# A change to a kernel

A Trainium2 kernel in raw Bass. Each change is traced through the code before it is run; then its result is given, and at the end why.

## The inputs

From the reference program:

~~~python
kernel_name = 'mk_recurrent_d1_jaxref_r4_699e76'
~~~

The reference program's inputs, by name, type and shape:

~~~text
L0_attn_x: float32 [4, 512, 512]
L0_attn_wq: float32 [2048, 512]
L0_attn_wk: float32 [512, 512]
L0_attn_wv: float32 [512, 512]
L0_attn_wo: float32 [512, 2048]
L0_ffn_gate_w: float32 [512, 1536]
L0_ffn_up_w: float32 [512, 1536]
L0_ffn_down_w: float32 [1536, 512]
L0_ffn_gate_scale: float32 [1536]
L0_ffn_up_scale: float32 [1536]
L0_ffn_down_scale: float32 [512]
~~~

## The kernel

This version passes the check below. Parts that the changes do not touch are left out, as marked.

~~~python
from contextlib import ExitStack
import concourse.bass as bass
from concourse import mybir
F32 = mybir.dt.float32
F32R = mybir.dt.float32r
I32 = mybir.dt.int32
ALU = mybir.AluOpType
ACT = mybir.ActivationFunctionType
P = 128
NB, S, D = 4, 512, 512
H, HKV, DH = 16, 4, 128
FF = 1536
EPS = 1e-5
KT = D // P
TT = S // P
MT = FF // P
NG = HKV
HG = H // HKV
PT = 2 + HG
ROT = DH // 2
BLOCKS = [(i, j) for i in range(TT) for j in range(i + 1)]
NBL = len(BLOCKS)
# ... lines 23 to 28 stand in the diff
F8_SCALE = 1.5 * 2.0**20
F8_FLOOR = 1.5 * 2.0**14
def attention_mlp_kernel(nc, x_nat, x_t, attn_w, out_w, mlp_w, scales, rope_tab, decay_tab, ident_in, out):
    ctx = ExitStack()
    with ctx:
        sem = lambda name: ctx.enter_context(nc.semaphore(name))
        def sb(name, shape, dt=F32, scope=ctx):
            return scope.enter_context(nc.sbuf_tensor(name, shape, dt))
        xn_dram = nc.dram_tensor("xn_split", (NB, P, 2, KT, S), F32, kind="Internal").ap()
        g_dram = nc.dram_tensor("mlp_gate", (KT, P, NB * S), F32, kind="Internal").ap()
# ... lines 39 to 61 stand in the diff
        mv = sb("mv", [P, TT, 2], scope=mlp)
        rs = sb("rs", [P, 6, TT], scope=mlp)
        rstd = sb("rstd", [P, NB, TT], scope=mlp)
        nmr = sb("nmr", [P, NB, TT], scope=mlp)
        mlp.close()
# ... lines 67 to 91 stand in the diff
                return xn0[:, part, k, :]
            return xn123[:, tb - 1, part, k, :]
        x_in = [sem("x_in0"), sem("x_in1")]; w_in = [sem("w_in0"), sem("w_in1")]; const_in = sem("const_in"); ident_sem = sem("ident_sem")
        stats_d = sem("stats_d"); var_d = sem("var_d"); pow_c = sem("pow_c"); pow_d = sem("pow_d"); newton = sem("newton")
        rstd_d = sem("rstd_d")
        normed = sem("normed"); ln_t = sem("ln_t"); ln_hi = sem("ln_hi"); ln_lo = sem("ln_lo")
        k_exp = sem("k_exp"); k_made = sem("k_made"); k_added = sem("k_added"); w_ready = sem("w_ready")
        gu_done = sem("gu_done"); silu_d = sem("silu_d"); f_d = sem("f_d"); f_hi = sem("f_hi"); f_lo = sem("f_lo")
        down_d = sem("down_d"); gate_d = sem("gate_d"); gate_out = [sem("gate_out0"), sem("gate_out1")]; xn_out = sem("xn_out")
        aw_in = sem("aw_in"); aw_hi = sem("aw_hi"); aw_lo = sem("aw_lo")
# ... lines 102 to 114 stand in the diff
                with eng.Fori(0, NB - 1) as b:
                    step(g * NB + b, g, b, b + 1, False, False, False)
                step(g * NB + (NB - 1), g, NB - 1, 0, True, False, False)
            g = NG - 1
            group_start(g)
            with eng.Fori(0, NB - 1) as b:
# ... lines 121 to 123 left out
        def _(sp):
            def load_x(tb):
                sp.dma_start(x_sb[:, tb % 2], x_nat[tb]).then_inc(x_in[tb % 2], 16)
            def load_w(m):
                if m >= 2:
                    sp.wait_ge(w_ready, m - 1)
                half = 3 * KT * P
                sp.dma_start(stage[:, (m % 2) * half:(m % 2 + 1) * half], mlp_w[m]).then_inc(w_in[m % 2], 16)
            def spill_xn(tb):
                sp.wait_ge(ln_lo, TT * (tb + 1))
                src = xn0[:] if tb == 0 else xn123[:, tb - 1]
                sp.dma_start(xn_dram[tb], src.bitcast(F32)).then_inc(xn_out, 16)
            load_x(0)
            sp.dma_start(ident[:], ident_in).then_inc(ident_sem, 16)
            load_w(0)
# ... lines 139 to 152 stand in the diff
            spill_xn(3)
            def load_aw(g):
                sp.dma_start(stage[:], attn_w[g]).then_inc(aw_in, 16)
            def store_gates(tb):
                for d in range(KT):
# ... lines 158 to 168 stand in the diff
            sp.wait_ge(xn_out, 16 * NB)
            for parity in range(2):
                sp.wait_ge(gate_out[parity], 8 * KT * NB)
            def group_start(g):
                if isinstance(g, int) and g == NG - 1:
                    return
                sp.wait_ge(ow_lo, g * HG + HG)
                sp.dma_start(stage[:], attn_w[g + 1]).then_inc(aw_in, 16)
            def step(n, g, b, b_next, edge, final, last):
                if not last:
                    sp.wait_ge(proj_d, n * PT + PT)
                    sp.dma_start(xn0[:].bitcast(F32), xn_dram[b_next]).then_inc(xn_in, 16)
                if edge:
                    sp.wait_ge(decayed, n * NBL + NBL)
                    sp.dma_start(decay[:], decay_tab[g + 1]).then_inc(decay_in, 16)
                    sp.wait_ge(aw_lo, g * PT + 2 * PT)
                    sp.dma_start(stage[:, 0:HG * D], out_w[g + 1]).then_inc(ow_in, 16)
                if final:
                    def load_fin(u):
                        sp.dma_start(fin_in[:, u % 2, 0, :], x_t[u, :, bass.ts(b, S)]).then_inc(fin_ld[u % 2], 16)
                        sp.dma_start(fin_in[:, u % 2, 1, :], g_dram[u, :, bass.ts(b, S)]).then_inc(fin_ld[u % 2], 16)
                    load_fin(0)
                    load_fin(1)
                    for u in range(KT):
                        sp.wait_ge(fin_d, b * KT + u + 1)
                        sp.dma_start(out[u, :, bass.ts(b, S)], fin[:, u % 2, :]).then_inc(stored[u % 2], 16)
                        if u + 2 < KT:
                            load_fin(u + 2)
            run_steps(sp, group_start, step)
            for parity in range(2):
                sp.wait_ge(stored[parity], 8 * KT * NB)
        @block.scalar
        def _(act):
# ... lines 202 to 216 stand in the diff
                    act.wait_ge(f_d, tb * MT + m - 1)
                act.activation(sg[:, m % 2, :], gu_ps[(2 * m) % 3][:], ACT.Silu,
# ... lines 219 to 236 stand in the diff
                norm(TT + m)
# ... lines 238 to 244 stand in the diff
            def ow_split_hi(g):
                act.wait_ge(ow_in, g * 16 + 16)
                for h in range(HG):
                    act.copy(ow[:, 0, h, :], stage[:, bass.ts(h, D)]).then_inc(ow_hi, 1)
            act.wait_ge(w_ready, MT)
            act.wait_ge(ln_t, NB * TT)
            for t in range(PT):
                aw_split_hi(0, t)
            with act.Fori(1, NB) as tb:
# ... lines 254 to 263 stand in the diff
                act.wait_ge(qk_sum, n * QK + r + 1)
# ... lines 265 to 271 stand in the diff
                    act.wait_ge(vt_d, n)
                act.copy(vt_sb[:], proj_ps[1][:]).then_inc(vt_copied, 1)
            def v_round(n):
                act.wait_ge(vt_d, n + 1)
# ... lines 276 to 289 stand in the diff
                    act.wait_ge(out_d, n * KT)
                act.copy(o_r[:, 0, :, bass.ts(i, P)],
                         o_ps[i % 2][:].rearrange("p (h c) -> p h c", h=HG)).then_inc(o_hi, 1)
            def score_round(n, t):
                act.wait_ge(decayed, n * NBL + t + 1)
                if t >= SRING:
                    act.wait_ge(pv_d, n * NBL + t - SRING + 1)
                elif t == 0:
# ... lines 298 to 319 stand in the diff
        def _(dve):
            def mean_var(tb):
                dve.wait_ge(x_in[tb % 2], 16 * (tb // 2 + 1))
                if tb >= 1:
                    dve.wait_ge(rstd_d, tb)
                for j in range(TT):
                    dve.bn_stats(stats[:, j, :], x_sb[:, tb % 2, j, :]).then_inc(stats_d, 1)
# ... lines 327 to 330 left out
                dve.tensor_scalar(rs[:, 0, :], mv[:, :, 1], EPS, None, ALU.add).then_inc(var_d, 1)
            def inv_std(tb):
                dve.wait_ge(pow_d, tb + 1)
                c = 9 * tb + 4
                dve.tensor_tensor(rs[:, 3, :], rs[:, 2, :], rs[:, 2, :], ALU.mult).then_inc(newton, 1)
                dve.wait_ge(newton, c + 1)
                dve.tensor_tensor(rs[:, 4, :], rs[:, 3, :], rs[:, 0, :], ALU.mult).then_inc(newton, 1)
                dve.wait_ge(newton, c + 2)
                dve.tensor_scalar(rs[:, 5, :], rs[:, 4, :], -0.5, 1.5, ALU.mult, ALU.add).then_inc(newton, 1)
                dve.wait_ge(newton, c + 3)
                dve.tensor_tensor(rstd[:, tb, :], rs[:, 5, :], rs[:, 2, :], ALU.mult).then_inc(newton, 1)
                dve.wait_ge(newton, c + 4)
                dve.tensor_tensor(rs[:, 3, :], mv[:, :, 0], rstd[:, tb, :], ALU.mult).then_inc(newton, 1)
                dve.wait_ge(newton, c + 5)
                dve.tensor_scalar(nmr[:, tb, :], rs[:, 3, :], -1.0, None, ALU.mult).then_inc(rstd_d, 1)
            def norm_lo(i):
                tb, j = divmod(i, TT)
                dve.wait_ge(ln_hi, i + 1)
# ... lines 349 to 371 stand in the diff
                dve.wait_ge(silu_d, tb * MT + m + 1)
                if m >= 2 or not (isinstance(tb, int) and tb == 0):
                    dve.wait_ge(f_lo, tb * MT + m - 1)
                dve.scalar_tensor_tensor(out=fz[:, m % 2, :], in0=gu_ps[(2 * m + 1) % 3][:],
# ... lines 376 to 400 stand in the diff
                dve.wait_ge(aw_hi, g * PT + t + 1)
                dve.tensor_tensor(aw[:, 1, t, :, :],
                                  stage[:, bass.ts(t, KT * P)].rearrange("p (k c) -> p k c", k=KT),
                                  aw[:, 0, t, :, :].bitcast(F32), ALU.subtract).then_inc(aw_lo, 1)
            def ow_split_lo(g):
                for h in range(HG):
                    dve.wait_ge(ow_hi, g * HG + h + 1)
                    dve.tensor_tensor(ow[:, 1, h, :], stage[:, bass.ts(h, D)],
                                      ow[:, 0, h, :].bitcast(F32), ALU.subtract).then_inc(ow_lo, 1)
            for t in range(PT):
                aw_split_lo(0, t)
            with dve.Fori(1, NB) as tb:
# ... lines 413 to 446 stand in the diff
                if t >= TRING:
                    dve.wait_ge(s_lo, n * NBL + t - TRING + 1)
                elif t == 0:
                    if_later(dve, n, lambda: dve.wait_ge(s_lo, n * NBL))
                dve.tensor_tensor(s_sb[:, t % TRING, :, :], sc_ps[t % TRING][:].rearrange("p (h c) -> p h c", h=HG),
                                  decay[:, i - j, :, :], ALU.mult).then_inc(decayed, 1)
            def o_rest(n, i):
                dve.wait_ge(o_hi, n * TT + i + 1)
                dve.tensor_tensor(o_r[:, 1, :, bass.ts(i, P)], o_ps[i % 2][:].rearrange("p (h c) -> p h c", h=HG),
# ... lines 456 to 462 stand in the diff
                dve.wait_ge(fin_ld[u % 2], b * 64 + (u // 2 + 1) * 32)
                dve.tensor_tensor(fin_in[:, u % 2, 1, :], acc[:, b, u, :], fin_in[:, u % 2, 1, :],
                                  ALU.mult).then_inc(fin_p, 1)
                dve.wait_ge(fin_p, b * KT + u + 1)
                if u >= 2:
                    dve.wait_ge(stored[u % 2], (b * (KT // 2) + u // 2) * 16)
                else:
                    if_later(dve, b, lambda: dve.wait_ge(stored[u % 2], b * (KT // 2) * 16))
# ... lines 471 to 481 stand in the diff
                if not last:
                    rotate(n + 1, 0)
                for i in range(TT):
# ... lines 485 to 499 stand in the diff
            run_steps(dve, lambda g: None, step)
        @block.gpsimd
        def _(pool):
            pool.memset(rs[:, 1, :], -0.5).then_inc(pow_c, 1)
            pool.wait_ge(pow_c, 1)
            def power(tb):
                pool.wait_ge(var_d, tb + 1)
                if tb >= 1:
                    pool.wait_ge(rstd_d, tb)
                pool.tensor_tensor(rs[:, 2, :], rs[:, 0, :], rs[:, 1, :], ALU.pow).then_inc(pow_d, 1)
            half = 3 * KT * P
# ... lines 511 to 520 stand in the diff
            power(1)
            w_add(1)
            for m in range(MT):
                if m + 2 < MT:
                    w_add(m + 2)
                if m % TT == 1 and m // TT + 2 < NB:
                    power(m // TT + 2)
                fuse_rest(0, m)
            with pool.Fori(1, NB) as tb:
# ... lines 530 to 562 stand in the diff
            def products(dst, pairs, start=True, stop=True):
                for x, (a, b) in enumerate(pairs):
                    last = pe.matmul(dst, a, b, start=start and x == 0, stop=stop and x == len(pairs) - 1)
# ... lines 566 to 575 stand in the diff
                first = isinstance(tb, int) and tb == 0
                if not first or q >= 3:
                    was = q - 3
                    pe.wait_ge(f_d if was % 2 else silu_d, tb * MT + was // 2 + 1)
                products(gu_ps[q % 3][:], [(gu_w[:, m, s, k, :], xn_tb(tb, part, k))
# ... lines 581 to 590 stand in the diff
            for i in range(TT):
                ln_transpose(i)
            pe.wait_ge(ln_lo, TT)
            for m in range(MT):
                pe.wait_ge(w_ready, m + 1)
# ... lines 596 to 612 stand in the diff
                if g_edge is not None:
# ... lines 614 to 628 stand in the diff
                    pe.wait_ge(v_lo, n)
                for j in range(TT):
                    last = pe.transpose(vt_ps[:, bass.ts(j, P)], vt_sb[:, bass.ts(j, P)], ident[:])
                last.then_inc(vt_d, 1)
            def projections(n, g_edge=None, skip_first=False):
                for tile in range(skip_first, PT):
                    project(n, tile, g_edge)
                    if tile == 3:
                        transpose_v(n)
            def scores(n, t):
                i, j = BLOCKS[t]
                if t >= TRING:
# ... lines 641 to 647 stand in the diff
                i, j = BLOCKS[t]
                if t == 0:
                    pe.wait_ge(v_lo, n + 1)
                if j == 0:
                    if i >= 2:
                        pe.wait_ge(o_lo, n * TT + i - 1)
                    elif i == 0:
                        if_later(pe, n, lambda: pe.wait_ge(o_lo, n * TT))
                pe.wait_ge(s_lo, n * NBL + t + 1)
# ... lines 657 to 671 stand in the diff
                        project(n + 1, 0, g_edge)
                    if t >= LAG:
                        times_v(n, t - LAG)
                if not last:
                    projections(n + 1, g_edge, skip_first=True)
# ... lines 677 to 687 stand in the diff
        wait()
def _constants():
    import numpy as np
    f = np.float32
    inv = f(1.0) / np.power(f(10000.0), np.arange(0, DH, 2, dtype=f) / f(DH)).astype(f)
    angle = (np.arange(S, dtype=f)[:, None] * inv[None, :]).astype(f).T.astype(np.float64)
    cos, sin = np.cos(angle), np.sin(angle)
    rope = np.stack([np.concatenate([cos, cos]), np.concatenate([-sin, sin])], axis=1).astype(f)
# ... lines 696 to 699 left out
    decay = table.reshape(NG, HG, P, TT, P).transpose(0, 2, 3, 1, 4).astype(f)
    return rope, np.ascontiguousarray(decay), np.eye(P, dtype=f)
def kernel(L0_attn_x, L0_attn_wq, L0_attn_wk, L0_attn_wv, L0_attn_wo, L0_ffn_gate_w, L0_ffn_up_w, L0_ffn_down_w,
# ... lines 703 to 708 left out
    x_nat = c(x.reshape(NB, TT, P, D).transpose(0, 2, 1, 3))
    x_t = c(x.reshape(NB * S, KT, P).transpose(1, 2, 0))
    wq = np.asarray(L0_attn_wq).reshape(NG, HG, DH, KT, P)
    wk = np.asarray(L0_attn_wk).reshape(NG, 1, DH, KT, P)
    wv = np.asarray(L0_attn_wv).reshape(NG, 1, DH, KT, P)
    attn_w = c(np.concatenate([wk, wv, wq], axis=1).transpose(0, 4, 1, 3, 2).reshape(NG, P, PT * KT * P))
    out_w = c(np.asarray(L0_attn_wo).reshape(D, NG, HG, P).transpose(1, 3, 2, 0).reshape(NG, P, HG * D))
# ... lines 716 to 720 left out
    rope, decay, ident = _constants()
    arrays = {"x_nat": x_nat, "x_t": x_t, "attn_w": attn_w, "out_w": out_w, "mlp_w": mlp_w, "scales": scales,
              "rope": rope, "decay": decay, "ident": ident}
    nc = bacc.Bacc("TRN2", target_bir_lowering=False, num_devices=1)
    args = [nc.dram_tensor(f"in_{k}", a.shape, F32, kind="ExternalInput").ap() for k, a in arrays.items()]
    out = nc.dram_tensor("out_t", (KT, P, NB * S), F32, kind="ExternalOutput").ap()
# ... lines 727 to 729 left out
    return got.reshape(D, NB, S).transpose(1, 2, 0)
~~~

## The check

Each version is built for the chip and then run in the instruction-level simulator with its race detector on. The run must end, and the outputs must be finite and agree with the reference within bounds. A version can fail by a data race, a semaphore race, a deadlock, NaN or inf, wrong values, a read of memory that it has not written, or a refusal by the build. The simulator fills memory that was never written with NaN and refuses most reads of bytes that still belong to an earlier tile.

## Change 1, to the kernel above

~~~diff
--- before.py
+++ after.py
@@ -23,6 +23,10 @@
 LAST = [max(t for t, (i, _) in enumerate(BLOCKS) if i == q) for q in range(TT)]
 LAG = 3
 SRING = 4
+HEAD = 3
+RRING = 3
+FLAG = 2
+FRING = FLAG + 1
 TRING = 3
 QK = 1 + HG
 EXP_MASK = 0x7F800000
@@ -39,23 +43,21 @@
         ident = sb("ident", [P, P])
         xn0 = sb("xn0", [P, 2, KT, S], F32R)
         stage = sb("stage", [P, PT * KT * P])
-        base = nc.sbuf_base
         early = ExitStack()
         x_sb = sb("x_sb", [P, 2, TT, D], scope=early)
-        xn_sb = sb("xn_sb", [P, 2, D], scope=early)
-        magic = sb("magic", [P, 3 * KT * P], scope=early)
-        nc_top_early = nc.sbuf_base
+        magic = sb("magic", [P, 2, 3 * KT * P], scope=early)
+        early_end = nc.sbuf_base
         early.close()
         aw = sb("aw", [P, 2, PT, KT, P], F32R)
-        pad = nc_top_early - nc.sbuf_base
-        if pad > 0:
-            sb("pad", [P, pad // 4])
+        rope = sb("rope", [P, 2, S])
+        assert nc.sbuf_base <= early_end
+        sb("rest_of_early", [P, max(early_end - nc.sbuf_base, 4) // 4])
         mlp = ExitStack()
         xn123 = sb("xn123", [P, NB - 1, 2, KT, S], F32R, scope=mlp)
         gu_w = sb("gu_w", [P, MT, 3, KT, P], F32R, scope=mlp)
         sg = sb("sg", [P, 2, S], scope=mlp)
         fz = sb("fz", [P, 2, S], scope=mlp)
-        fsplit = sb("fsplit", [P, 3, 2, S], F32R, scope=mlp)
+        fsplit = sb("fsplit", [P, FRING, 2, S], F32R, scope=mlp)
         gout = sb("gout", [P, 2, S], scope=mlp)
         scale_sb = sb("scale_sb", [P, 2 * MT + KT], scope=mlp)
         stats = sb("stats", [P, TT, 6], scope=mlp)
@@ -67,25 +69,24 @@
         q_r = sb("q_r", [P, 2, HG, S], F32R)
         k_r = sb("k_r", [P, 2, S], F32R)
         v_r = sb("v_r", [P, 2, TT, DH], F32R)
-        rot1 = sb("rot1", [P, 2, S])
-        rot2 = sb("rot2", [P, 2, S])
+        ow = sb("ow", [P, 2, HG, D], F32R)
+        s_sb = sb("s_sb", [P, TRING, HG, P])
         vt_sb = sb("vt_sb", [P, S])
-        rope = sb("rope", [P, 2, S])
-        ow = sb("ow", [P, 2, HG, D], F32R)
+        acc = sb("acc", [P, NB, KT, S])
         o_r = sb("o_r", [P, 2, HG, S], F32R)
-        s_sb = sb("s_sb", [P, TRING, HG, P])
         s_r = sb("s_r", [P, SRING, 2, HG, P], F32R)
         decay = sb("decay", [P, TT, HG, P])
-        acc = sb("acc", [P, NB, KT, S])
+        rot1 = sb("rot1", [P, RRING, S])
+        rot2 = sb("rot2", [P, RRING, S])
         fin_in = sb("fin_in", [P, 2, 2, S])
         fin = sb("fin", [P, 2, S])
         bank = [ctx.enter_context(nc.psum_tensor(f"bank{i}", [P, 512], F32)) for i in range(8)]
         down_ps = bank[0:4]
         gu_ps = bank[4:7]
-        ln_ps = bank[7]
         sc_ps = bank[0:3]
         o_ps = [bank[3], bank[6]]
-        proj_ps = bank[4:6]
+        proj_ps = [bank[4], bank[5], bank[0], bank[1], bank[2], bank[4]]
+        out_ps = [bank[5], bank[0], bank[4], bank[5]]
         vt_ps = bank[7]
         def xn_tb(tb, part, k):
             if isinstance(tb, int) and tb == 0:
@@ -102,13 +103,15 @@
         ow_in = sem("ow_in"); ow_hi = sem("ow_hi"); ow_lo = sem("ow_lo")
         rope_in = sem("rope_in"); decay_in = sem("decay_in"); xn_in = sem("xn_in")
         zeroed = sem("zeroed")
-        proj_d = sem("proj_d"); rot_d = sem("rot_d"); qk_sum = sem("qk_sum"); qk_hi = sem("qk_hi"); qk_lo = sem("qk_lo")
+        proj_d = sem("proj_d"); turned = sem("turned"); rot_d = sem("rot_d"); qk_sum = sem("qk_sum"); qk_hi = sem("qk_hi"); qk_lo = sem("qk_lo")
         vt_copied = sem("vt_copied"); vt_d = sem("vt_d"); v_hi = sem("v_hi"); v_lo = sem("v_lo")
         score_d = sem("score_d"); decayed = sem("decayed"); s_hi = sem("s_hi"); s_lo = sem("s_lo")
         pv_d = sem("pv_d"); o_hi = sem("o_hi"); o_lo = sem("o_lo")
         out_d = sem("out_d"); acc_d = sem("acc_d")
         fin_ld = [sem("fin_ld0"), sem("fin_ld1")]; fin_p = sem("fin_p"); fin_d = sem("fin_d"); stored = [sem("stored0"), sem("stored1")]
         block = ctx.enter_context(nc.Block())
+        def ln_ps(i):
+            return down_ps[i] if i < TT else bank[7]
         def run_steps(eng, group_start, step):
             with eng.Fori(0, NG - 1) as g:
                 group_start(g)
@@ -139,14 +142,16 @@
             load_w(1)
             load_x(1)
             sp.dma_start(scale_sb[:], scales).then_inc(const_in, 16)
-            spill_xn(0)
-            sp.wait_ge(normed, TT)
+            sp.wait_ge(ln_t, TT)
             load_x(2)
             for m in range(2, MT):
                 load_w(m)
-                if m == 6:
-                    sp.wait_ge(normed, 2 * TT)
+                if m == 2:
+                    spill_xn(0)
+                if m == 5:
+                    sp.wait_ge(ln_t, 2 * TT)
                     load_x(3)
+                if m == 7:
                     spill_xn(1)
                 if m == 10:
                     spill_xn(2)
@@ -158,11 +163,13 @@
                     sp.wait_ge(gate_d, tb * KT + d + 1)
                     sp.dma_start(g_dram[d, :, bass.ts(tb, S)], gout[:, d % 2, :]).then_inc(gate_out[d % 2], 16)
             sp.wait_ge(w_ready, MT)
+            sp.wait_ge(ln_t, NB * TT)
             load_aw(0)
+            sp.dma_start(rope[:], rope_tab).then_inc(rope_in, 16)
             store_gates(0)
             with sp.Fori(1, NB) as tb:
                 store_gates(tb)
-            sp.dma_start(rope[:], rope_tab).then_inc(rope_in, 16)
+            sp.wait_ge(down_d, NB * MT)
             sp.dma_start(decay[:], decay_tab[0]).then_inc(decay_in, 16)
             sp.wait_ge(aw_lo, PT)
             sp.dma_start(stage[:, 0:HG * D], out_w[0]).then_inc(ow_in, 16)
@@ -202,15 +209,13 @@
             def norm(i):
                 tb, j = divmod(i, TT)
                 act.wait_ge(rstd_d, tb + 1)
-                if i >= 2:
-                    act.wait_ge(ln_t, i - 1)
-                act.activation(xn_sb[:, i % 2, :], x_sb[:, tb % 2, j, :], ACT.Identity,
+                act.activation(x_sb[:, tb % 2, j, :], x_sb[:, tb % 2, j, :], ACT.Identity,
                                bias=nmr[:, tb, j:j + 1], scale=rstd[:, tb, j:j + 1]).then_inc(normed, 1)
             def norm_hi(i):
                 tb, j = divmod(i, TT)
                 act.wait_ge(ln_t, i + 1)
                 dst = xn0[:, 0, :, bass.ts(j, P)] if tb == 0 else xn123[:, tb - 1, 0, :, bass.ts(j, P)]
-                act.copy(dst, ln_ps[:].rearrange("p (k c) -> p k c", k=KT)).then_inc(ln_hi, 1)
+                act.copy(dst, ln_ps(i)[:].rearrange("p (k c) -> p k c", k=KT)).then_inc(ln_hi, 1)
             def silu_gate(tb, m):
                 act.wait_ge(gu_done, tb * (2 * MT) + 2 * m + 1)
                 if m >= 2 or not (isinstance(tb, int) and tb == 0):
@@ -219,18 +224,18 @@
                                scale=scale_sb[:, m:m + 1]).then_inc(silu_d, 1)
             def fuse_hi(tb, m):
                 act.wait_ge(f_d, tb * MT + m + 1)
-                if m >= 3 or not (isinstance(tb, int) and tb == 0):
-                    act.wait_ge(down_d, tb * MT + m - 2)
-                act.copy(fsplit[:, m % 3, 0, :], fz[:, m % 2, :]).then_inc(f_hi, 1)
+                if m >= FRING or not (isinstance(tb, int) and tb == 0):
+                    act.wait_ge(down_d, tb * MT + m - FRING + 1)
+                act.copy(fsplit[:, m % FRING, 0, :], fz[:, m % 2, :]).then_inc(f_hi, 1)
             def gates(tb):
                 act.wait_ge(down_d, tb * MT + MT)
                 for d in range(KT):
-                    if d >= 2 or not (isinstance(tb, int) and tb == 0):
-                        act.wait_ge(gate_out[d % 2], (tb * (KT // 2) + d // 2) * 16)
+                    act.wait_ge(gate_out[d % 2], (tb * (KT // 2) + d // 2 + 1) * 16)
                     act.activation(gout[:, d % 2, :], down_ps[d][:], ACT.Silu,
                                    scale=scale_sb[:, 2 * MT + d:2 * MT + d + 1]).then_inc(gate_d, 1)
             for i in range(TT):
                 norm(i)
+            for i in range(TT):
                 norm_hi(i)
             act.wait_ge(const_in, 16)
             for m in range(MT):
@@ -238,7 +243,6 @@
                 silu_gate(0, m)
                 fuse_hi(0, m)
                 norm_hi(TT + m)
-            gates(0)
             def aw_split_hi(g, t):
                 act.wait_ge(aw_in, g * 16 + 16)
                 act.copy(aw[:, 0, t, :, :], stage[:, bass.ts(t, KT * P)]).then_inc(aw_hi, 1)
@@ -254,10 +258,9 @@
                 for m in range(MT):
                     silu_gate(tb, m)
                     fuse_hi(tb, m)
-                gates(tb)
-            act.wait_ge(down_d, NB * MT)
-            for parity in range(2):
-                act.wait_ge(gate_out[parity], 8 * KT * NB)
+                    if m == FLAG - 1:
+                        gates(tb - 1)
+            gates(NB - 1)
             act.wait_ge(xn_out, 16 * NB)
             def qk_round(n, r):
                 first = isinstance(n, int) and n == 0
@@ -265,7 +268,18 @@
                 if not first:
                     act.wait_ge(score_d, n * NBL)
                 dst = k_r[:, 0, :] if r == 0 else q_r[:, 0, r - 1, :]
-                act.copy(dst, rot1[:, r % 2, :]).then_inc(qk_hi, 1)
+                act.copy(dst, rot1[:, r % RRING, :]).then_inc(qk_hi, 1)
+            def turn(n, r):
+                first = isinstance(n, int) and n == 0
+                tile = 0 if r == 0 else r + 1
+                ps = proj_ps[tile]
+                act.wait_ge(proj_d, n * PT + tile + 1)
+                if r >= RRING:
+                    act.wait_ge(qk_sum, n * QK + r - RRING + 1)
+                elif r == 0 and not first:
+                    act.wait_ge(qk_sum, n * QK)
+                act.copy(rot2[0:ROT, r % RRING, :], ps[ROT:, :])
+                act.copy(rot2[ROT:, r % RRING, :], ps[0:ROT, :]).then_inc(turned, 1)
             def copy_vt(n):
                 act.wait_ge(proj_d, n * PT + 2)
                 if not (isinstance(n, int) and n == 0):
@@ -276,14 +290,17 @@
                 if not (isinstance(n, int) and n == 0):
                     act.wait_ge(pv_d, n * NBL)
                 act.copy(v_r[:, 0, :, :], vt_ps[:].rearrange("p (t e) -> p t e", t=TT)).then_inc(v_hi, 1)
-            def projections(n, early=lambda: None):
-                early()
+            def projections(n):
                 copy_vt(n)
+                turn(n, 1)
                 qk_round(n, 0)
+                turn(n, 2)
                 qk_round(n, 1)
                 v_round(n)
-                for r in range(2, QK):
-                    qk_round(n, r)
+                for r in range(3, QK):
+                    turn(n, r)
+                    qk_round(n, r - 1)
+                qk_round(n, QK - 1)
             def o_round(n, i):
                 act.wait_ge(pv_d, n * NBL + LAST[i] + 1)
                 if not (isinstance(n, int) and n == 0) and i == 0:
@@ -298,22 +315,30 @@
                     if_later(act, n, lambda: act.wait_ge(pv_d, n * NBL))
                 act.copy(s_r[:, t % SRING, 0, :, :], s_sb[:, t % TRING, :, :]).then_inc(s_hi, 1)
             def step(n, g, b, b_next, edge, final, last):
-                for t in range(NBL):
+                for t in range(HEAD, NBL):
                     score_round(n, t)
-                    if edge and 1 <= t <= PT:
-                        aw_split_hi(g + 1, t - 1)
+                    if edge and t < NBL - 1:
+                        aw_split_hi(g + 1, t - HEAD)
                     for i in range(TT):
                         if t == LAST[i] + LAG + 1:
                             o_round(n, i)
+                if not last:
+                    turn(n + 1, 0)
                 for i in range(TT):
                     if LAST[i] + LAG + 1 >= NBL:
                         o_round(n, i)
-                if not last:
-                    projections(n + 1)
+                if last:
+                    return
+                projections(n + 1)
+                for t in range(HEAD):
+                    score_round(n + 1, t)
                 if edge:
                     act.wait_ge(out_d, n * KT + KT)
                     ow_split_hi(g + 1)
+            turn(0, 0)
             projections(0)
+            for t in range(HEAD):
+                score_round(0, t)
             ow_split_hi(0)
             run_steps(act, lambda g: None, step)
         @block.vector
@@ -349,23 +374,23 @@
                 parts = xn0 if tb == 0 else xn123[:, tb - 1]
                 hi = parts[:, 0, :, bass.ts(j, P)]
                 lo = parts[:, 1, :, bass.ts(j, P)]
-                dve.tensor_tensor(lo, ln_ps[:].rearrange("p (k c) -> p k c", k=KT), hi.bitcast(F32),
+                dve.tensor_tensor(lo, ln_ps(i)[:].rearrange("p (k c) -> p k c", k=KT), hi.bitcast(F32),
                                   ALU.subtract).then_inc(ln_lo, 1)
             half = 3 * KT * P
             def w_magic(m):
                 raw = stage[:, (m % 2) * half:(m % 2 + 1) * half]
                 dve.wait_ge(w_in[m % 2], 16 * (m // 2 + 1))
-                if m >= 1:
-                    dve.wait_ge(w_ready, m)
-                dve.tensor_scalar(magic[:].bitcast(I32), raw.bitcast(I32), EXP_MASK, None,
+                if m >= 2:
+                    dve.wait_ge(w_ready, m - 1)
+                dve.tensor_scalar(magic[:, m % 2, :].bitcast(I32), raw.bitcast(I32), EXP_MASK, None,
                                   ALU.bitwise_and).then_inc(k_exp, 1)
                 dve.wait_ge(k_exp, m + 1)
-                dve.tensor_scalar(magic[:], magic[:], F8_SCALE, F8_FLOOR, ALU.mult, ALU.max).then_inc(k_made, 1)
+                dve.tensor_scalar(magic[:, m % 2, :], magic[:, m % 2, :], F8_SCALE, F8_FLOOR, ALU.mult, ALU.max).then_inc(k_made, 1)
             def w_round(m):
                 raw = stage[:, (m % 2) * half:(m % 2 + 1) * half]
                 dve.wait_ge(k_added, m + 1)
                 dve.tensor_tensor(gu_w[:, m, :, :, :], raw.rearrange("p (a k c) -> p a k c", a=3, k=KT),
-                                  magic[:].rearrange("p (a k c) -> p a k c", a=3, k=KT),
+                                  magic[:, m % 2, :].rearrange("p (a k c) -> p a k c", a=3, k=KT),
                                   ALU.subtract).then_inc(w_ready, 1)
             def fuse(tb, m):
                 dve.wait_ge(gu_done, tb * (2 * MT) + 2 * m + 2)
@@ -376,25 +401,24 @@
                                          scalar=scale_sb[:, MT + m:MT + m + 1], in1=sg[:, m % 2, :],
                                          op0=ALU.mult, op1=ALU.mult).then_inc(f_d, 1)
             mean_var(0)
+            inv_std(0)
             w_magic(0)
-            inv_std(0)
+            w_magic(1)
+            for i in range(TT):
+                norm_lo(i)
             w_round(0)
             mean_var(1)
-            for i in range(TT):
-                norm_lo(i)
-            w_magic(1)
             inv_std(1)
-            w_round(1)
             dve.wait_ge(const_in, 16)
             for m in range(MT):
+                if m + 1 < MT:
+                    w_round(m + 1)
                 if m + 2 < MT:
                     w_magic(m + 2)
+                fuse(0, m)
+                norm_lo(TT + m)
                 if m % TT == 1 and m // TT + 2 < NB:
                     mean_var(m // TT + 2)
-                fuse(0, m)
-                norm_lo(TT + m)
-                if m + 2 < MT:
-                    w_round(m + 2)
                 if m % TT == 2 and m // TT + 2 < NB:
                     inv_std(m // TT + 2)
             def aw_split_lo(g, t):
@@ -413,34 +437,38 @@
                 for m in range(MT):
                     fuse(tb, m)
             dve.wait_ge(down_d, NB * MT)
-            for parity in range(2):
-                dve.wait_ge(gate_out[parity], 8 * KT * NB)
             dve.wait_ge(xn_out, 16 * NB)
             dve.wait_ge(rope_in, 16)
             def rotate(n, r):
                 first = isinstance(n, int) and n == 0
                 tile = 0 if r == 0 else r + 1
-                ps = proj_ps[tile % 2]
                 dve.wait_ge(proj_d, n * PT + tile + 1)
-                if r >= 2:
-                    dve.wait_ge(qk_lo, n * QK + r - 1)
+                if r >= RRING:
+                    dve.wait_ge(qk_lo, n * QK + r - RRING + 1)
                 elif r == 0 and not first:
                     dve.wait_ge(qk_lo, n * QK)
-                dve.tensor_tensor(rot1[:, r % 2, :], ps[:], rope[:, 0, :], ALU.mult)
-                dve.tensor_tensor(rot2[0:ROT, r % 2, :], ps[ROT:, :], rope[0:ROT, 1, :], ALU.mult)
-                dve.tensor_tensor(rot2[ROT:, r % 2, :], ps[0:ROT, :], rope[ROT:, 1, :], ALU.mult).then_inc(rot_d, 1)
+                dve.tensor_tensor(rot1[:, r % RRING, :], proj_ps[tile][:], rope[:, 0, :], ALU.mult)
+                dve.wait_ge(turned, n * QK + r + 1)
+                dve.tensor_tensor(rot2[:, r % RRING, :], rot2[:, r % RRING, :], rope[:, 1, :],
+                                  ALU.mult).then_inc(rot_d, 1)
+            def qk_rest(n, r):
+                dve.wait_ge(qk_hi, n * QK + r + 1)
+                dst, hi = (k_r[:, 1, :], k_r[:, 0, :]) if r == 0 else (q_r[:, 1, r - 1, :], q_r[:, 0, r - 1, :])
+                dve.tensor_tensor(dst, rot1[:, r % RRING, :], hi.bitcast(F32), ALU.subtract).then_inc(qk_lo, 1)
             def v_rest(n):
                 dve.wait_ge(v_hi, n + 1)
                 dve.tensor_tensor(v_r[:, 1, :, :], vt_ps[:].rearrange("p (t e) -> p t e", t=TT),
                                   v_r[:, 0, :, :].bitcast(F32), ALU.subtract).then_inc(v_lo, 1)
-            def projections(n, skip_first=False):
-                if not skip_first:
-                    rotate(n, 0)
+            def projections(n):
                 rotate(n, 1)
+                qk_rest(n, 0)
                 rotate(n, 2)
+                qk_rest(n, 1)
                 v_rest(n)
                 for r in range(3, QK):
                     rotate(n, r)
+                    qk_rest(n, r - 1)
+                qk_rest(n, QK - 1)
             def decay_block(n, t):
                 i, j = BLOCKS[t]
                 dve.wait_ge(score_d, n * NBL + t + 1)
@@ -456,7 +484,7 @@
                                   o_r[:, 0, :, bass.ts(i, P)].bitcast(F32), ALU.subtract).then_inc(o_lo, 1)
             def accumulate(n, b, u):
                 dve.wait_ge(out_d, n * KT + u + 1)
-                dve.tensor_tensor(acc[:, b, u, :], proj_ps[u % 2][:], acc[:, b, u, :], ALU.add).then_inc(acc_d, 1)
+                dve.tensor_tensor(acc[:, b, u, :], out_ps[u][:], acc[:, b, u, :], ALU.add).then_inc(acc_d, 1)
             def finish(n, b, u):
                 accumulate(n, b, u)
                 dve.wait_ge(acc_d, n * KT + KT + u + 1)
@@ -471,11 +499,10 @@
                 dve.tensor_tensor(fin[:, u % 2, :], fin_in[:, u % 2, 1, :], fin_in[:, u % 2, 0, :],
                                   ALU.add).then_inc(fin_d, 1)
             def step(n, g, b, b_next, edge, final, last):
-                dve.wait_ge(decay_in, g * 16 + 16)
-                for t in range(NBL):
+                for t in range(HEAD, NBL):
                     decay_block(n, t)
-                    if edge and 1 <= t <= PT:
-                        aw_split_lo(g + 1, t - 1)
+                    if edge and t < NBL - 1:
+                        aw_split_lo(g + 1, t - HEAD)
                     for i in range(TT):
                         if t == LAST[i] + LAG + 1:
                             o_rest(n, i)
@@ -485,15 +512,24 @@
                     if LAST[i] + LAG + 1 >= NBL:
                         o_rest(n, i)
                 if not last:
-                    projections(n + 1, skip_first=True)
+                    projections(n + 1)
                 for u in range(KT):
+                    if u == KT - 1 and not last:
+                        if edge:
+                            dve.wait_ge(decay_in, g * 16 + 32)
+                        for t in range(HEAD):
+                            decay_block(n + 1, t)
                     if final:
                         finish(n, b, u)
                     else:
                         accumulate(n, b, u)
                 if edge:
                     ow_split_lo(g + 1)
+            rotate(0, 0)
             projections(0)
+            dve.wait_ge(decay_in, 16)
+            for t in range(HEAD):
+                decay_block(0, t)
             dve.wait_ge(zeroed, 1)
             dve.sem_inc(acc_d, KT)
             ow_split_lo(0)
@@ -511,10 +547,10 @@
             def w_add(m):
                 raw = stage[:, (m % 2) * half:(m % 2 + 1) * half]
                 pool.wait_ge(k_made, m + 1)
-                pool.tensor_tensor(raw, raw, magic[:], ALU.add).then_inc(k_added, 1)
+                pool.tensor_tensor(raw, raw, magic[:, m % 2, :], ALU.add).then_inc(k_added, 1)
             def fuse_rest(tb, m):
                 pool.wait_ge(f_hi, tb * MT + m + 1)
-                pool.tensor_tensor(fsplit[:, m % 3, 1, :], fz[:, m % 2, :], fsplit[:, m % 3, 0, :].bitcast(F32),
+                pool.tensor_tensor(fsplit[:, m % FRING, 1, :], fz[:, m % 2, :], fsplit[:, m % FRING, 0, :].bitcast(F32),
                                    ALU.subtract).then_inc(f_lo, 1)
             power(0)
             w_add(0)
@@ -530,33 +566,27 @@
                 for m in range(MT):
                     fuse_rest(tb, m)
             pool.wait_ge(down_d, NB * MT)
-            for parity in range(2):
-                pool.wait_ge(gate_out[parity], 8 * KT * NB)
-            pool.wait_ge(xn_out, 16 * NB)
-            def qk_add(n, r):
-                pool.wait_ge(rot_d, n * QK + r + 1)
-                pool.tensor_tensor(rot1[:, r % 2, :], rot1[:, r % 2, :], rot2[:, r % 2, :], ALU.add).then_inc(qk_sum, 1)
-            def qk_rest(n, r):
-                pool.wait_ge(qk_hi, n * QK + r + 1)
-                dst, hi = (k_r[:, 1, :], k_r[:, 0, :]) if r == 0 else (q_r[:, 1, r - 1, :], q_r[:, 0, r - 1, :])
-                pool.tensor_tensor(dst, rot1[:, r % 2, :], hi.bitcast(F32), ALU.subtract).then_inc(qk_lo, 1)
+            pool.memset(acc[:], 0.0).then_inc(zeroed, 1)
             def projections(n):
-                qk_add(n, 0)
-                for r in range(1, QK):
-                    qk_add(n, r)
-                    qk_rest(n, r - 1)
-                qk_rest(n, QK - 1)
+                for r in range(QK):
+                    pool.wait_ge(rot_d, n * QK + r + 1)
+                    pool.tensor_tensor(rot1[:, r % RRING, :], rot1[:, r % RRING, :], rot2[:, r % RRING, :],
+                                       ALU.add).then_inc(qk_sum, 1)
             def score_rest(n, t):
                 pool.wait_ge(s_hi, n * NBL + t + 1)
                 pool.tensor_tensor(s_r[:, t % SRING, 1, :, :], s_sb[:, t % TRING, :, :],
                                    s_r[:, t % SRING, 0, :, :].bitcast(F32), ALU.subtract).then_inc(s_lo, 1)
             def step(n, g, b, b_next, edge, final, last):
-                for t in range(NBL):
+                for t in range(HEAD, NBL):
                     score_rest(n, t)
-                if not last:
-                    projections(n + 1)
+                if last:
+                    return
+                projections(n + 1)
+                for t in range(HEAD):
+                    score_rest(n + 1, t)
             projections(0)
-            pool.memset(acc[:], 0.0).then_inc(zeroed, 1)
+            for t in range(HEAD):
+                score_rest(0, t)
             run_steps(pool, lambda g: None, step)
         @block.tensor
         def _(pe):
@@ -566,10 +596,10 @@
                 return last
             def ln_transpose(i):
                 pe.wait_ge(normed, i + 1)
-                if i >= 1:
+                if i > TT:
                     pe.wait_ge(ln_lo, i)
                 for k in range(KT):
-                    last = pe.transpose(ln_ps[:, bass.ts(k, P)], xn_sb[:, i % 2, bass.ts(k, P)], ident[:])
+                    last = pe.transpose(ln_ps(i)[:, bass.ts(k, P)], x_sb[:, i // TT % 2, i % TT, bass.ts(k, P)], ident[:])
                 last.then_inc(ln_t, 1)
             def gate_up(tb, m, s):
                 q = 2 * m + s
@@ -581,10 +611,12 @@
                                            for part in range(2) for k in range(KT)]).then_inc(gu_done, 1)
             def down(tb, m):
                 pe.wait_ge(f_lo, tb * MT + m + 1)
-                if m == 0 and not (isinstance(tb, int) and tb == 0):
+                if m == 0 and isinstance(tb, int) and tb == 0:
+                    pe.wait_ge(ln_lo, TT)
+                elif m == 0:
                     pe.wait_ge(gate_d, tb * KT)
                 for d in range(KT):
-                    last = products(down_ps[d][:], [(gu_w[:, m, 2, d, :], fsplit[:, m % 3, part, :]) for part in range(2)],
+                    last = products(down_ps[d][:], [(gu_w[:, m, 2, d, :], fsplit[:, m % FRING, part, :]) for part in range(2)],
                                     start=(m == 0), stop=(m == MT - 1))
                 last.then_inc(down_d, 1)
             pe.wait_ge(ident_sem, 16)
@@ -596,17 +628,16 @@
                 gate_up(0, m, 0)
                 gate_up(0, m, 1)
                 ln_transpose(TT + m)
-                if m >= 1:
-                    down(0, m - 1)
-            down(0, MT - 1)
-            pe.wait_ge(ln_lo, NB * TT)
+                if m >= FLAG:
+                    down(0, m - FLAG)
             with pe.Fori(1, NB) as tb:
                 for m in range(MT):
                     gate_up(tb, m, 0)
                     gate_up(tb, m, 1)
-                    if m >= 1:
-                        down(tb, m - 1)
-                down(tb, MT - 1)
+                    if m >= FLAG:
+                        down(tb, m - FLAG)
+                    else:
+                        down(tb - 1, m - FLAG + MT)
             SPLIT = [(0, 0), (0, 1), (1, 0)]
             def project(n, tile, g_edge=None):
                 first = isinstance(n, int) and n == 0
@@ -614,15 +645,15 @@
                     pe.wait_ge(aw_lo, g_edge * PT + tile + 1)
                 if tile == 0 and not first:
                     pe.wait_ge(xn_in, n * 16)
-                if tile < 2:
-                    if not first:
-                        pe.wait_ge(acc_d, (n - 1) * KT + 3 + tile)
-                elif tile == 3:
-                    pe.wait_ge(vt_copied, n + 1)
-                else:
-                    pe.wait_ge(rot_d, n * QK + max(tile - 2, 1))
-                products(proj_ps[tile % 2][:], [(aw[:, a, tile, k, :], xn0[:, c, k, :])
-                                                for a, c in SPLIT for k in range(KT)]).then_inc(proj_d, 1)
+                if tile < 2 and not first:
+                    pe.wait_ge(acc_d, (n - 1) * KT + 3 + tile)
+                elif 2 <= tile < PT - 1 and not first:
+                    pe.wait_ge(decayed, n * NBL)
+                elif tile == PT - 1:
+                    pe.wait_ge(rot_d, n * QK + 1)
+                    pe.wait_ge(turned, n * QK + 1)
+                products(proj_ps[tile][:], [(aw[:, a, tile, k, :], xn0[:, c, k, :])
+                                            for a, c in SPLIT for k in range(KT)]).then_inc(proj_d, 1)
             def transpose_v(n):
                 pe.wait_ge(vt_copied, n + 1)
                 if not (isinstance(n, int) and n == 0):
@@ -641,7 +672,7 @@
                     pe.wait_ge(decayed, n * NBL + t - TRING + 1)
                 elif t == 0:
                     pe.wait_ge(qk_lo, n * QK + QK)
-                    if_later(pe, n, lambda: pe.wait_ge(decayed, n * NBL))
+                    if_later(pe, n, lambda: pe.wait_ge(acc_d, n * KT + 2))
                 products(sc_ps[t % TRING][:], [(k_r[:, a, bass.ts(j, P)], q_r[:, c, :, bass.ts(i, P)])
                                                for a, c in SPLIT]).then_inc(score_d, 1)
             def times_v(n, t):
@@ -657,15 +688,23 @@
                 products(o_ps[i % 2][:], [(v_r[:, a, j, :], s_r[:, t % SRING, c, :, :]) for a, c in SPLIT],
                          start=(j == 0), stop=(j == i)).then_inc(pv_d, 1)
             def out_projection(n, g, u, last):
-                if u >= 2 or last:
-                    pe.wait_ge(acc_d, n * KT + KT + u - 1)
+                if u == 0:
+                    pe.wait_ge(acc_d, n * KT + KT) if last else pe.wait_ge(vt_copied, n + 2)
+                elif u == 1:
+                    if not last:
+                        pe.wait_ge(rot_d, n * QK + QK + 2)
+                        pe.wait_ge(turned, n * QK + QK + 2)
+                elif u == 2:
+                    if not last:
+                        pe.wait_ge(rot_d, n * QK + 2 * QK)
+                        pe.wait_ge(turned, n * QK + 2 * QK)
                 else:
-                    pe.wait_ge(rot_d, n * QK + 2 * QK + u - 1)
-                products(proj_ps[u % 2][:], [(ow[:, a, h, bass.ts(u, P)], o_r[:, c, h, :])
-                                             for h in range(HG) for a, c in SPLIT]).then_inc(out_d, 1)
+                    pe.wait_ge(acc_d, n * KT + KT + 1)
+                products(out_ps[u][:], [(ow[:, a, h, bass.ts(u, P)], o_r[:, c, h, :])
+                                        for h in range(HG) for a, c in SPLIT]).then_inc(out_d, 1)
             def step(n, g, b, b_next, edge, final, last):
                 g_edge = g + 1 if edge else None
-                for t in range(NBL + LAG):
+                for t in range(HEAD, NBL + LAG):
                     if t < NBL:
                         scores(n, t)
                     if t == NBL and not last:
@@ -677,11 +716,21 @@
                 pe.wait_ge(o_lo, n * TT + TT)
                 pe.wait_ge(ow_lo, g * HG + HG)
                 for u in range(KT):
+                    if u == KT - 1 and not last:
+                        for t in range(HEAD):
+                            scores(n + 1, t)
                     out_projection(n, g, u, last)
+            pe.wait_ge(f_d, NB * MT - 1)
+            project(0, 0, 0)
+            for m in range(MT - FLAG, MT):
+                down(NB - 1, m)
             pe.wait_ge(silu_d, NB * MT)
             pe.wait_ge(f_d, NB * MT)
-            projections(0, 0)
+            project(0, 1, 0)
             pe.wait_ge(gate_d, NB * KT)
+            projections(0, 0, skip_first=2)
+            for t in range(HEAD):
+                scores(0, t)
             run_steps(pe, lambda g: None, step)
 def if_later(eng, n, wait):
     if not isinstance(n, int) or n > 0:
~~~

### Trace

1. Hunks in diff order.
 - Constants: HEAD, RRING, FLAG=2, FRING=3.
 - SBUF: xn_sb dropped, magic two-slot, rope moved behind aw in the early region, attention buffers reordered, rot1/rot2 three slots.
 - PSUM: ln_ps becomes a function over banks 0–3 and 7; proj_ps has six entries and out_ps four. Semaphore turned is new.
 - SP: spills and x loads move; rope loads early; a down_d wait precedes decay.
 - ACT: norm in place in x_sb, the fsplit ring, new gates waits, gates called late, turn on rot2, HEAD rounds.
 - DVE: prologue reordered, magic slots, rotate uses turned, qk_rest moves in, decay head.
 - Pool: magic slots, acc memset earlier, qk_rest removed, HEAD rounds.
 - PE: transposes read x_sb, down lags by FLAG, projection and output bank waits change, head scores, last downs mixed with project(0, 0).

2. Does the early region fit? x_sb is 2·4·512·4 = 16384 bytes and magic is 2·1536·4 = 12288, together 28672. aw is 24576 and rope is 4096, also 28672, so `assert nc.sbuf_base <= early_end` holds at equality and the filler is 4 bytes. The shared base is ident 512 + xn0 16384 + stage 12288 = 29184. The mlp scope is 49152 + 73728 + 4096 + 4096 + 12288 + 4096 = 147456 plus under 1 KiB of small tiles. The attention set also adds up to 147456. The total is about 206 thousand bytes against roughly 208 KiB (212992) usable in the Trainium skill's SBUF page. It fits.

3. In-place norm: can ACT overwrite x_sb while bn_stats still reads it? `act.wait_ge(rstd_d, tb + 1)` follows DVE's chain through stats and variance, so the reads are over. Can load_x(2) overwrite slot 0 while PE transposes it? `sp.wait_ge(ln_t, TT)` stands before it, and load_x(3) has `sp.wait_ge(ln_t, 2 * TT)`. This closes.

4. ln_ps banks: transposes 0–3 use banks 0–3 once each, and transpose 4 is the first on bank 7. From i=5 `pe.wait_ge(ln_lo, i)` orders reuse. ACT reads a bank after ln_t and DVE reads it after ln_hi. down(0,0) writes banks 0–3 only after `pe.wait_ge(ln_lo, TT)`. No bank is shared at once.

5. Magic: w_magic(2) overwrites slot 0 after `dve.wait_ge(w_ready, m - 1)` = 1, thus after w_round(0). Pool's add is ahead of that through k_added. At trip m DVE runs w_round(m+1), w_magic(m+2), fuse, norm_lo. Pool runs w_add(m+2), power, fuse_rest. At m=1, w_magic(3) needs w_ready 2, given by w_round(1) at m=0, and load_w(3) needs the same count. Power(2) needs mean_var(2) later in that DVE trip, whose fuse(0,1) waits for f_lo 0 only; no ring of waits forms.

6. SP during the MLP prologue: at m=5 it waits for ln_t 8, met by ln_transpose(7) in PE trip 3. DVE's w_magic(5) runs in DVE trip 3, and load_w(5) is issued before that SP wait. At m=7 spill_xn(1) needs ln_lo 8, from DVE trip 3. At m=10 spill_xn(2) needs ln_lo 12, from DVE trip 7, while load_w(11) is needed in DVE trip 9. No stall here.

7. fsplit: at m=3 ACT waits for down_d 1, and PE ran down(0,0) at its m=2. PE's first loop ends with down_d=10, leaving down(0,10) and down(0,11) for the Fori. In trip tb=1, fuse_hi(1,0) waits for 12+0-2 = 10, which is met. fuse_hi(1,1) waits for 11, met by down(0,10) at PE m=0 of tb=1 through `down(tb - 1, m - FLAG + MT)`. Slots agree because MT is a multiple of 3.

8. Reuse of the early region: SP waits for `w_ready` MT and `ln_t` 16 before load_aw(0) and the rope load. These cover magic, stage and x_sb users. ACT splits aw and enters its Fori. SP then stands in store_gates(0).

9. gates with tb=1: ACT reaches `if m == FLAG - 1: gates(tb - 1)` at m=1, so the argument value is 0. `act.wait_ge(down_d, tb * MT + MT)` asks for 12; down(0,11) runs in PE at tb=1, m=1, after gate_up(1,1), and its f_lo 12 was produced in the first loop. It is met.
 The next line is `act.wait_ge(gate_out[d % 2], (tb * (KT // 2) + d // 2 + 1) * 16)`. With tb=0, d=0 this is gate_out[0] ≥ 16. Who raises gate_out[0]? The printed increment is in store_gates: `sp.dma_start(g_dram[d, :, ...], gout[:, d % 2, :]).then_inc(gate_out[d % 2], 16)`. It stands behind `sp.wait_ge(gate_d, tb * KT + d + 1)`, which is gate_d ≥ 1 for its first trip.
 gate_d is raised by the activation after the gate_out wait: `.then_inc(gate_d, 1)`. ACT waits for SP's first store, and SP waits for ACT's first gate.

10. Could the +1 be a matching shift elsewhere? The kept final wait is 8·KT·NB = 128 per parity. Stores per parity are 2 per tb times 4 tb = 8, times 16 = 128. That equals the stores alone, so no initial credit is in that count, and the diff adds no sem_inc on gate_out. The old expression `(tb * (KT // 2) + d // 2) * 16` counted earlier stores of the slot: 0 for the first use. The new one counts the store of the gate not yet computed. The few unprinted kernel lines lie in run_steps' tail and the statistics, so they are not a likely place for a credit.

11. Can anything else free the ring? PE at tb=1, m=2 runs gate_up and then down(1,0), which waits for `gate_d` ≥ 4. DVE and Pool run out of silu_d and f_hi from ACT. SP cannot skip store_gates. All engines come to rest.

12. Remaining places, briefly. Later hazards such as rot2 written by ACT and scaled by DVE under turned, or the acc memset after down_d NB·MT, lie beyond the stall. Operands there look legal: Pool touches only SBUF, and DVE's rotate has one PSUM input. Turn's two copies in one engine write disjoint halves. None is reached.

13. Weighing: the MLP prologue shows no earlier race, unwritten read or space refusal. The first gate wait asks for a completion that follows from itself, on every schedule. The forecast is a hang with ACT at gate_out[0] ≥ 16 and SP at gate_d ≥ 1.

Verdict before the run: it deadlocks (chance of passing: 2 in 100).

### Result

The version deadlocked.

~~~text
DeadlockException: Deadlock detected!
simulate(): machine quiescent with 40 timeline(s) still parked — deadlock:
  core 0 I-1459: parked on SemWait { wait: SyncWait { sync_type: semaphore, id: 121, ant_name: Some("silu_d"), wait_mode: sem_ge_reg, wait_value: None, wait_reg: Some("DVE_tmp_1456") }, receive_overhead_ns: 11 }
  core 0 I-2358: parked on SemWait { wait: SyncWait { sync_type: semaphore, id: 123, ant_name: Some("f_hi"), wait_mode: sem_ge_reg, wait_value: None, wait_reg: Some("Pool_tmp_2355") }, receive_overhead_ns: 35 }
  core 0 I-3220: parked on SemWait { wait: SyncWait { sync_type: semaphore, id: 126, ant_name: Some("gate_d"), wait_mode: sem_ge_reg, wait_value: None, wait_reg: Some("PE_tmp_3217") }, receive_overhead_ns: 29 }
~~~

## Trying a fix

Step 9 found it, with step 10's arithmetic. The printed rows fit: PE is parked on gate_d, DVE on silu_d, Pool on f_hi. The other parked rows, ACT's and SP's included, are not shown. The repair must count earlier stores only, so the +1 goes.

~~~diff
--- before.py
+++ after.py
@@ -231,5 +231,5 @@
                 act.wait_ge(down_d, tb * MT + MT)
                 for d in range(KT):
-                    act.wait_ge(gate_out[d % 2], (tb * (KT // 2) + d // 2 + 1) * 16)
+                    act.wait_ge(gate_out[d % 2], (tb * (KT // 2) + d // 2) * 16)
                     act.activation(gout[:, d % 2, :], down_ps[d][:], ACT.Silu,
                                    scale=scale_sb[:, 2 * MT + d:2 * MT + d + 1]).then_inc(gate_d, 1)
~~~

The first two gates now ask for 0, and d=2 asks for 16, the store of d=0, which gate_d has already released. Later blocks count the last use of each gout slot, up to 112 of the final 128. No space or increment changes. The remaining risk is a fault in the attention part, which the hang kept from running; its printed bank and ring counts agree. Chance of passing: 90 in 100.

The patched version failed with a data race.

~~~text
PsumBankConflict: PSUM bank conflict (core 0): Activation READ(bank4) and the earlier DVE READ(bank4) both use PSUM bank 4, partitions 64-95, and nothing orders them: the earlier instruction is DVE instruction #167 and engine Activation is only synchronized with DVE instructions through #166. Two engines may not access one 2048-byte PSUM bank within the same 32-partition quadrant at the same time, reads included and whether or not their bytes overlap (here partitions 0-127 on DVE and 64-127 on Activation): the bank is one single-ported RAM per partition and the hardware does not arbitrate. On trn2 the NEFF runs to completion and NRT reports TRAINIUM_NC_ERROR_TYPE_PSUM_COLLISION (NRT_EXEC_COMPLETED_WITH_ERR, code 1004), a colliding read can return corrupted data and a colliding Activation or DVE write is mostly dropped; measured for every pairing of a PE write, an Activation read or write and a DVE read or write in one block, clean across quadrants and across banks. Order the two with a semaphore wait, or put them on different banks. (neuron-cc's scheduler fences such pairs, in a pass
~~~

### A second try, on top of the first

The first try's cause was right: the hang is gone, and a fault it hid now shows. The message names ACT's read of bank 4, partitions 64-127, unordered against DVE instruction #167. The first copy in turn(0, 0) reads ps[ROT:] of proj_ps[0]; rotate(0, 0) reads that bank into rot1. Both wait only for proj_d, and `dve.wait_ge(turned, ...)` stands after DVE's read. The last DVE instruction of the MLP is fuse(NB-1, MT-1); if mean_var's left-out lines hold four aggregates, as is likely, it is #166, which ACT already waited for through f_d. The change split this bank's reads over two engines. The repair must order them for every r: the wait for turned goes before the rot1 product, needing no new semaphore. The printed copy_vt, v_rest and o_rest already have single or ordered readers.

~~~diff
--- before.py
+++ after.py
@@ -448,6 +448,6 @@
                 elif r == 0 and not first:
                     dve.wait_ge(qk_lo, n * QK)
+                dve.wait_ge(turned, n * QK + r + 1)
                 dve.tensor_tensor(rot1[:, r % RRING, :], proj_ps[tile][:], rope[:, 0, :], ALU.mult)
-                dve.wait_ge(turned, n * QK + r + 1)
                 dve.tensor_tensor(rot2[:, r % RRING, :], rot2[:, r % RRING, :], rope[:, 1, :],
                                   ALU.mult).then_inc(rot_d, 1)
~~~

DVE now reads each projection bank only after both ACT copies, in all five rotations. No new ring of waits can form: rot_d already stood behind turned, the moved product raises no semaphore, and turn needs only proj_d and earlier qk_sum. Space and counts stay. PE's later writes still wait for rot_d and turned. A further hidden fault in the attention steps remains the main risk. Chance of passing: 87 in 100.

The patched version passed the check.

The run confirms both patches together: the moved wait cures the bank conflict, though the patched version was not run on a chip. It gives up the overlap of DVE's rot1 product with ACT's two copies, which one shared bank did not allow. Making turn wait for DVE's read would also order the two readers, with a new semaphore; that was not run. The first try's "its printed bank and ring counts agree" overlooked two unordered readers of one bank. The second try guessed at mean_var's left-out lines for #166; the engines, the bank and the partitions in the message point to turn and rotate without that count.

## Why change 1 failed

The code decides the first fault: a wait must not need an increment that only follows from passing it. Before the change the count lacked the +1, and the first two gates skipped the wait, so a slot's first use needed no store. A chip running the failing program would hang too: the Trainium skill's page on debugging hangs names unsatisfiable semaphore waits as a cause.

The second fault falls under the rule on the Trainium skill's PSUM page: two engines may not access one bank in the same 32-partition quadrant at once, and two reads count. A common wait for PE's product orders each reader after PE, but not the readers among themselves. Before the change DVE alone read each rotated tile from its projection bank, with all three products in rotate, so its own queue kept those reads apart.

The trace in hindsight. The forecast was right. Step 9 decided it, and step 10's recount of 128 per parity from stores alone holds.

Step 5 is false in "whose fuse(0,1) waits for f_lo 0 only": the guard `m >= 2 or not (...)` skips the f_lo wait there, and fuse(0, 1) waits for gu_done 4 and silu_d 2. The conclusion of no ring stands.

Step 10 partly rested on left-out lines ("not a likely place for a credit"). The patched version passed with no credit added and with the final wait of 128 kept, which agrees with it.

Step 12 set the later hazards aside. It looked at rot2 under turned and at DVE's operands, but not at ACT and DVE reading one projection bank. The run after the first try showed that race, which the hang had hidden.

To carry over. When the count of a ring-slot wait is raised, check that every increment it asks for can come without passing that wait, from earlier uses of the slot or from a credit granted before the first use; a final wait for all uses must count such a credit too. When a change splits the accesses to a PSUM bank over two engines, check that a wait orders any two that touch the same 32-partition quadrant, reads included.
